# Retuned slot spacing of the small-network chain and the split of the power-table growth between the Pool and Vector engines

A Trainium2 kernel in raw Bass, reviewed for correctness before it was run.

## The reference

~~~python
import numpy as np
import jax
import jax.numpy as jnp
def _softmax(x, axis=-1):
    return jax.nn.softmax(x, axis=axis)
def _gelu(x):
    return jax.nn.gelu(x, approximate=True)
def _silu(x):
    return jax.nn.silu(x)
def _sigmoid(x):
    return jax.nn.sigmoid(x)
def _layernorm(x, axis=-1, eps=1e-05):
    m = jnp.mean(x, axis=axis, keepdims=True)
    v = jnp.var(x, axis=axis, keepdims=True)
    return (x - m) / jnp.sqrt(v + eps)
def _scatter_add(tgt, idx, src, axis=0):
    return tgt.at[idx].add(src)
def _segment_sum(src, seg, n):
    return jax.ops.segment_sum(src, seg, n)
kernel_name = 'mk_prb_d2_jaxref_r8_25bf72'
def setup_inputs(seed: int=0):
    np.random.seed(seed)
    _w = jnp.asarray
    def _L0_attn_setup():
        import jax, jax.numpy as jnp
        import numpy as np
        DEPTH, DIM, DFF, VOCAB = (4, 64, 256, 512)
        EPS = 1e-05
        def layernorm(x, w, b):
            mu = jnp.mean(x, axis=-1, keepdims=True)
            var = jnp.mean((x - mu) ** 2, axis=-1, keepdims=True)
            return (x - mu) * jax.lax.rsqrt(var + EPS) * w + b
        def sconv(x, phazor_c, last_conv_c):
            B, L, D = x.shape
            r = jnp.abs(phazor_c)
            p = jnp.tanh(r) * jnp.exp(1j * jnp.angle(phazor_c))
            prog = p[None, :] ** jnp.arange(L, dtype=jnp.float32)[:, None]
            filt_fft = jnp.fft.fft(prog, n=2 * L, axis=0)
            x_fft = jnp.fft.fft(x.astype(jnp.complex64), n=2 * L, axis=1)
            conv = jnp.fft.ifft(filt_fft[None] * x_fft, axis=1)[:, :L]
            conv = conv + last_conv_c[None, None, :] * prog[None] * p[None, None, :]
            return conv.real.astype(x.dtype)
        def _forward(x, Win, bin, ln1_w, ln1_b, phz_re, phz_im, lc_re, lc_im, sc_lin, ln2_w, ln2_b, W1, b1, W2, b2, lnl_w, lnl_b, Wout, bout):
            h = jnp.einsum('blv,dv->bld', x, Win) + bin
            def body(h, p):
                l1w, l1b, pr, pi, lr, li, scl, l2w, l2b, w1, b1_, w2, b2_ = p
                y = jax.nn.silu(layernorm(h, l1w, l1b))
                y = sconv(y, pr + 1j * pi, lr + 1j * li)
                h = h + y * scl
                y = layernorm(h, l2w, l2b)
                y = jax.nn.silu(jnp.einsum('bld,fd->blf', y, w1) + b1_)
                y = jnp.einsum('blf,df->bld', y, w2) + b2_
                return (h + y, None)
            xs = (ln1_w, ln1_b, phz_re, phz_im, lc_re, lc_im, sc_lin, ln2_w, ln2_b, W1, b1, W2, b2)
            h, _ = jax.lax.scan(body, h, xs)
            h = layernorm(h, lnl_w, lnl_b)
            return jnp.einsum('bld,vd->blv', h, Wout) + bout
        key = jax.random.key(seed)
        ks = jax.random.split(key, 20)
        f32 = jnp.float32
        inp = {}
        inp['x'] = jax.random.normal(ks[0], (2, 512, VOCAB), dtype=f32)
        inp['Win'] = jax.random.normal(ks[1], (DIM, VOCAB), dtype=f32) * VOCAB ** (-0.5)
        inp['bin'] = jnp.zeros((DIM,), f32)
        inp['ln1_w'] = jnp.ones((DEPTH, DIM), f32)
        inp['ln1_b'] = jnp.zeros((DEPTH, DIM), f32)
        ang = 2 * np.pi * jnp.arange(DIM, dtype=f32) / DIM
        mag = jnp.abs(jax.random.normal(ks[2], (DEPTH, DIM), dtype=f32))
        inp['phz_re'] = mag * jnp.cos(ang)[None]
        inp['phz_im'] = mag * jnp.sin(ang)[None]
        inp['lc_re'] = jax.random.normal(ks[3], (DEPTH, DIM), dtype=f32)
        inp['lc_im'] = jax.random.normal(ks[4], (DEPTH, DIM), dtype=f32)
        inp['sc_lin'] = jnp.ones((DEPTH, DIM), f32)
        inp['ln2_w'] = jnp.ones((DEPTH, DIM), f32)
        inp['ln2_b'] = jnp.zeros((DEPTH, DIM), f32)
        inp['W1'] = jax.random.normal(ks[5], (DEPTH, DFF, DIM), dtype=f32) * DIM ** (-0.5)
        inp['b1'] = jnp.zeros((DEPTH, DFF), f32)
        inp['W2'] = jax.random.normal(ks[6], (DEPTH, DIM, DFF), dtype=f32) * DFF ** (-0.5)
        inp['b2'] = jnp.zeros((DEPTH, DIM), f32)
        inp['lnl_w'] = jnp.ones((DIM,), f32)
        inp['lnl_b'] = jnp.zeros((DIM,), f32)
        inp['Wout'] = jax.random.normal(ks[7], (VOCAB, DIM), dtype=f32) * DIM ** (-0.5)
        inp['bout'] = jnp.zeros((VOCAB,), f32)
        return inp
    _L0_attn_in = _L0_attn_setup()
    def _L0_ffn_setup():
        import jax, jax.numpy as jnp
        import numpy as np
        H, FF = (512, 1792)
        B, S = (4, 256)
        key = jax.random.key(seed)
        ks = jax.random.split(key, 7)
        x = jax.random.normal(ks[0], (B, S, H), dtype=jnp.float32)
        gate_t = jax.random.randint(ks[1], (FF, H), -1, 2, dtype=jnp.int32)
        up_t = jax.random.randint(ks[2], (FF, H), -1, 2, dtype=jnp.int32)
        down_t = jax.random.randint(ks[3], (H, FF), -1, 2, dtype=jnp.int32)
        gate_s = jax.random.uniform(ks[4], (FF,), jnp.float32, 0.01, 0.1)
        up_s = jax.random.uniform(ks[5], (FF,), jnp.float32, 0.01, 0.1)
        down_s = jax.random.uniform(ks[6], (H,), jnp.float32, 0.01, 0.1)
        return {'x': x, 'gate_t': gate_t, 'up_t': up_t, 'down_t': down_t, 'gate_s': gate_s, 'up_s': up_s, 'down_s': down_s}
    _L0_ffn_in = _L0_ffn_setup()
    def _L1_attn_setup():
        import jax, jax.numpy as jnp
        import numpy as np
        BH = 32
        BW = 32
        key = jax.random.key(seed)
        k1, k2, k3, k4 = jax.random.split(key, 4)
        B, S, K, N = (2, 256, 512, 512)
        data = jax.random.normal(k1, (B, S, K), dtype=jnp.float32)
        weight = jax.random.normal(k2, (N, K), dtype=jnp.float32) * 0.02
        bias = jax.random.normal(k3, (N,), dtype=jnp.float32) * 0.02
        Nb, Kb = (N // BH, K // BW)
        block_on = jax.random.uniform(k4, (Nb, Kb)) < 0.3
        mask = jnp.repeat(jnp.repeat(block_on, BH, axis=0), BW, axis=1).astype(jnp.int32)
        return {'data': data, 'mask': mask, 'weight': weight, 'bias': bias}
    _L1_attn_in = _L1_attn_setup()
    def _L1_ffn_setup():
        import jax, jax.numpy as jnp
        import numpy as np
        HIDDEN = 512
        INTER = 1376
        RANK = 128
        B, S = (2, 256)
        key = jax.random.key(seed)
        ks = jax.random.split(key, 7)
        sc = 0.02
        return {'x': jax.random.normal(ks[0], (B, S, HIDDEN), dtype=jnp.float32), 'U1': jax.random.normal(ks[1], (HIDDEN, RANK), dtype=jnp.float32) * sc, 'V1': jax.random.normal(ks[2], (RANK, 2 * INTER), dtype=jnp.float32) * sc, 'U2': jax.random.normal(ks[3], (INTER, RANK), dtype=jnp.float32) * sc, 'V2': jax.random.normal(ks[4], (RANK, HIDDEN), dtype=jnp.float32) * sc, 'b1': jax.random.normal(ks[5], (2 * INTER,), dtype=jnp.float32) * sc, 'b2': jax.random.normal(ks[6], (HIDDEN,), dtype=jnp.float32) * sc}
    _L1_ffn_in = _L1_ffn_setup()
    _d = {'L0_attn_x': _L0_attn_in['x'], 'L0_attn_Win': _L0_attn_in['Win'], 'L0_attn_bin': _L0_attn_in['bin'], 'L0_attn_ln1_w': _L0_attn_in['ln1_w'], 'L0_attn_ln1_b': _L0_attn_in['ln1_b'], 'L0_attn_phz_re': _L0_attn_in['phz_re'], 'L0_attn_phz_im': _L0_attn_in['phz_im'], 'L0_attn_lc_re': _L0_attn_in['lc_re'], 'L0_attn_lc_im': _L0_attn_in['lc_im'], 'L0_attn_sc_lin': _L0_attn_in['sc_lin'], 'L0_attn_ln2_w': _L0_attn_in['ln2_w'], 'L0_attn_ln2_b': _L0_attn_in['ln2_b'], 'L0_attn_W1': _L0_attn_in['W1'], 'L0_attn_b1': _L0_attn_in['b1'], 'L0_attn_W2': _L0_attn_in['W2'], 'L0_attn_b2': _L0_attn_in['b2'], 'L0_attn_lnl_w': _L0_attn_in['lnl_w'], 'L0_attn_lnl_b': _L0_attn_in['lnl_b'], 'L0_attn_Wout': _L0_attn_in['Wout'], 'L0_attn_bout': _L0_attn_in['bout'], 'L0_ffn_gate_t': _L0_ffn_in['gate_t'], 'L0_ffn_up_t': _L0_ffn_in['up_t'], 'L0_ffn_down_t': _L0_ffn_in['down_t'], 'L0_ffn_gate_s': _L0_ffn_in['gate_s'], 'L0_ffn_up_s': _L0_ffn_in['up_s'], 'L0_ffn_down_s': _L0_ffn_in['down_s'], 'L1_attn_mask': _L1_attn_in['mask'], 'L1_attn_weight': _L1_attn_in['weight'], 'L1_attn_bias': _L1_attn_in['bias'], 'L1_ffn_U1': _L1_ffn_in['U1'], 'L1_ffn_V1': _L1_ffn_in['V1'], 'L1_ffn_U2': _L1_ffn_in['U2'], 'L1_ffn_V2': _L1_ffn_in['V2'], 'L1_ffn_b1': _L1_ffn_in['b1'], 'L1_ffn_b2': _L1_ffn_in['b2']}
    _x0 = _d['L0_attn_x']
    _d['L0_attn_x'] = jax.random.normal(jax.random.fold_in(jax.random.key(seed), 1), (4, 256, 512), dtype=_x0.dtype)
    del _x0
    return _d
def reference(L0_attn_x, L0_attn_Win, L0_attn_bin, L0_attn_ln1_w, L0_attn_ln1_b, L0_attn_phz_re, L0_attn_phz_im, L0_attn_lc_re, L0_attn_lc_im, L0_attn_sc_lin, L0_attn_ln2_w, L0_attn_ln2_b, L0_attn_W1, L0_attn_b1, L0_attn_W2, L0_attn_b2, L0_attn_lnl_w, L0_attn_lnl_b, L0_attn_Wout, L0_attn_bout, L0_ffn_gate_t, L0_ffn_up_t, L0_ffn_down_t, L0_ffn_gate_s, L0_ffn_up_s, L0_ffn_down_s, L1_attn_mask, L1_attn_weight, L1_attn_bias, L1_ffn_U1, L1_ffn_V1, L1_ffn_U2, L1_ffn_V2, L1_ffn_b1, L1_ffn_b2):
    def _L0_attn_ref(x, Win, bin, ln1_w, ln1_b, phz_re, phz_im, lc_re, lc_im, sc_lin, ln2_w, ln2_b, W1, b1, W2, b2, lnl_w, lnl_b, Wout, bout):
        import jax, jax.numpy as jnp
        import numpy as np
        DEPTH, DIM, DFF, VOCAB = (4, 64, 256, 512)
        EPS = 1e-05
        def layernorm(x, w, b):
            mu = jnp.mean(x, axis=-1, keepdims=True)
            var = jnp.mean((x - mu) ** 2, axis=-1, keepdims=True)
            return (x - mu) * jax.lax.rsqrt(var + EPS) * w + b
        def sconv(x, phazor_c, last_conv_c):
            B, L, D = x.shape
            r = jnp.abs(phazor_c)
            p = jnp.tanh(r) * jnp.exp(1j * jnp.angle(phazor_c))
            prog = p[None, :] ** jnp.arange(L, dtype=jnp.float32)[:, None]
            filt_fft = jnp.fft.fft(prog, n=2 * L, axis=0)
            x_fft = jnp.fft.fft(x.astype(jnp.complex64), n=2 * L, axis=1)
            conv = jnp.fft.ifft(filt_fft[None] * x_fft, axis=1)[:, :L]
            conv = conv + last_conv_c[None, None, :] * prog[None] * p[None, None, :]
            return conv.real.astype(x.dtype)
        def _forward(x, Win, bin, ln1_w, ln1_b, phz_re, phz_im, lc_re, lc_im, sc_lin, ln2_w, ln2_b, W1, b1, W2, b2, lnl_w, lnl_b, Wout, bout):
            h = jnp.einsum('blv,dv->bld', x, Win) + bin
            def body(h, p):
                l1w, l1b, pr, pi, lr, li, scl, l2w, l2b, w1, b1_, w2, b2_ = p
                y = jax.nn.silu(layernorm(h, l1w, l1b))
                y = sconv(y, pr + 1j * pi, lr + 1j * li)
                h = h + y * scl
                y = layernorm(h, l2w, l2b)
                y = jax.nn.silu(jnp.einsum('bld,fd->blf', y, w1) + b1_)
                y = jnp.einsum('blf,df->bld', y, w2) + b2_
                return (h + y, None)
            xs = (ln1_w, ln1_b, phz_re, phz_im, lc_re, lc_im, sc_lin, ln2_w, ln2_b, W1, b1, W2, b2)
            h, _ = jax.lax.scan(body, h, xs)
            h = layernorm(h, lnl_w, lnl_b)
            return jnp.einsum('bld,vd->blv', h, Wout) + bout
        return _forward(x, Win, bin, ln1_w, ln1_b, phz_re, phz_im, lc_re, lc_im, sc_lin, ln2_w, ln2_b, W1, b1, W2, b2, lnl_w, lnl_b, Wout, bout)
    def _L0_ffn_ref(x, gate_t, up_t, down_t, gate_s, up_s, down_s):
        import jax, jax.numpy as jnp
        import numpy as np
        H, FF = (512, 1792)
        B, S = (4, 256)
        Bb, Ss, Hh = x.shape
        x_flat = x.reshape(Bb * Ss, Hh)
        gate_w = gate_t.astype(jnp.float32) * gate_s[:, None]
        up_w = up_t.astype(jnp.float32) * up_s[:, None]
        down_w = down_t.astype(jnp.float32) * down_s[:, None]
        gate_out = x_flat @ gate_w.T
        up_out = x_flat @ up_w.T
        hidden = jax.nn.silu(gate_out) * up_out
        out_flat = hidden @ down_w.T
        return out_flat.reshape(Bb, Ss, -1)
    def _L1_attn_ref(data, mask, weight, bias):
        import jax, jax.numpy as jnp
        import numpy as np
        BH = 32
        BW = 32
        N, K = weight.shape
        Nb, Kb = (N // BH, K // BW)
        bm = mask.reshape(Nb, BH, Kb, BW).sum(axis=(1, 3)) > 0
        wb = weight.reshape(Nb, BH, Kb, BW) * bm[:, None, :, None].astype(weight.dtype)
        w = wb.reshape(N, K)
        out = jnp.einsum('bsk,nk->bsn', data, w) + bias
        return out
    def _L1_ffn_ref(x, U1, V1, U2, V2, b1, b2):
        import jax, jax.numpy as jnp
        import numpy as np
        HIDDEN = 512
        INTER = 1376
        RANK = 128
        B, S = (2, 256)
        P = jnp.einsum('bsh,hr->bsr', x, U1)
        H = jnp.einsum('bsr,rf->bsf', P, V1) + b1
        gate, up = (H[..., :INTER], H[..., INTER:])
        act = jax.nn.silu(gate) * up
        Z = jnp.einsum('bsi,ir->bsr', act, U2)
        out = jnp.einsum('bsr,rh->bsh', Z, V2) + b2
        return out
    x = L0_attn_x
    xn = _layernorm(x, axis=-1)
    x = x + _L0_attn_ref(xn, L0_attn_Win, L0_attn_bin, L0_attn_ln1_w, L0_attn_ln1_b, L0_attn_phz_re, L0_attn_phz_im, L0_attn_lc_re, L0_attn_lc_im, L0_attn_sc_lin, L0_attn_ln2_w, L0_attn_ln2_b, L0_attn_W1, L0_attn_b1, L0_attn_W2, L0_attn_b2, L0_attn_lnl_w, L0_attn_lnl_b, L0_attn_Wout, L0_attn_bout) + _L0_ffn_ref(xn, L0_ffn_gate_t, L0_ffn_up_t, L0_ffn_down_t, L0_ffn_gate_s, L0_ffn_up_s, L0_ffn_down_s)
    xn = _layernorm(x, axis=-1)
    x = x + _L1_attn_ref(xn, L1_attn_mask, L1_attn_weight, L1_attn_bias) + _L1_ffn_ref(xn, L1_ffn_U1, L1_ffn_V1, L1_ffn_U2, L1_ffn_V2, L1_ffn_b1, L1_ffn_b2)
    return x
_drawn_inputs = setup_inputs
def setup_inputs(seed=0):
    import zlib
    import numpy as np
    out = dict(_drawn_inputs(seed))
    spreads = {'L0_attn_bin': (0.0, 0.1),
     'L0_attn_ln1_w': (1.0, 0.2),
     'L0_attn_ln1_b': (0.0, 0.1),
     'L0_attn_sc_lin': (1.0, 0.2),
     'L0_attn_ln2_w': (1.0, 0.2),
     'L0_attn_ln2_b': (0.0, 0.401),
     'L0_attn_b1': (0.0, 0.482),
     'L0_attn_b2': (0.0, 0.1),
     'L0_attn_lnl_w': (1.0, 0.2),
     'L0_attn_lnl_b': (0.0, 0.1),
     'L0_attn_bout': (0.0, 0.1)}
    factors = {'L1_attn_bias': 200.0,
     'L1_ffn_U1': 8.0,
     'L1_ffn_V1': 8.0,
     'L1_ffn_U2': 8.0,
     'L1_ffn_V2': 8.0,
     'L1_ffn_b1': 8.0,
     'L1_ffn_b2': 200.0,
     'L1_attn_weight': 64.0}
    for name, (base, spread) in spreads.items():
        noise = np.random.default_rng([zlib.crc32(name.encode()), seed]).standard_normal(out[name].shape)
        drawn = base * np.exp(spread * noise) if base else spread * noise
        out[name] = jnp.asarray(drawn.astype(out[name].dtype))
    for name, factor in factors.items():
        out[name] = (out[name] * factor).astype(out[name].dtype)
    return out
~~~

## The kernel before

This version passed the check below.

Parts that the change does not touch are left out, as marked.

~~~python
from contextlib import ExitStack
import concourse.bass as bass
from concourse import mybir
F32 = mybir.dt.float32
F32R = mybir.dt.float32r
F16 = mybir.dt.float16
I32 = mybir.dt.int32
ALU = mybir.AluOpType
ACT = mybir.ActivationFunctionType
AX = mybir.AxisListType
P = 128
NTOK, D = 1024, 512
NBLK = 2
BT = NTOK // NBLK
TPB = BT // P
KT = D // P
SEQ = 256
SPB = BT // SEQ
DEPTH, DIM, DFF = 4, 64, 256
FH = DFF // P
FF = 1792
FT = FF // P
INTER, RANK = 1376, 128
IT = -(-INTER // P)
MB = 32
EPS = 1e-5
SEED = 1597463007.0
NSTAGE = 6
RING = 6
DPIECES = 4
EARLY = (("ident", P), ("sign", 1), ("gate_s", FT), ("up_s", FT), ("re", DEPTH), ("im", DEPTH),
         ("lc_p", DEPTH), ("lc_q", DEPTH), ("scl", DEPTH), ("ln1_w", DEPTH), ("ln1_b", DEPTH),
         ("ln2_w", DEPTH), ("ln2_b", DEPTH), ("lnl_w", 1), ("lnl_b", 1), ("b1", DEPTH * FH),
         ("fb_gate", IT), ("fb_up", IT))
LATE = (("win", KT * DIM), ("w2", DEPTH * FH * DIM), ("twoeye", DIM), ("blockones", P))
def columns(parts):
    at, n = {}, 0
    for name, width in parts:
        at[name] = n
        n += width
    return at, n
EARLY_AT, N_EARLY = columns(EARLY)
LATE_AT, N_LATE = columns(LATE)
def chunks_of(total):
    return [(c, min(c + D, total)) for c in range(0, total, D)]
V1_CHUNKS = chunks_of(2 * INTER)
U2_CHUNKS = chunks_of(IT * RANK)
def build_order():
    def ln_big(layer, b):
        return ([("stats", layer, b, t) for t in range(TPB)] + [("root", layer, b, 0, TPB)]
                + [("norm", layer, b, t) for t in range(TPB)])
    def chain(b):
        jobs = [(0, [("win", b), ("ln", b)]), (LN_SLOTS, [("scale", b)])]
        for l in range(DEPTH):
            jobs += [(1, [("t1", b, l)]), (1, [("scan", b, l)]), (SCAN_SLOTS, [("z", b, l), ("ln", b)]),
                     (LN_SLOTS, [("scale", b)]), (1, [("t3", b, l)]), (1, [("low", b)]), (LOW_SLOTS, [("w1", b, l)]),
                     (ACT_SLOTS, [("w2", b, l), ("ln", b)]), (LN_SLOTS, [("scale", b)])]
        jobs += [(1, [("tf", b)]), (1, [("low", b)]), (LOW_SLOTS, [("wo", b, 0), ("wo", b, 1)]),
                 (1, [("wo", b, 2), ("wo", b, 3)])]
        return jobs
    slots = []
    for b in range(NBLK):
        for f in range(FT):
            slots += [[("gate", b, f)], [("up", b, f)]]
        for t in range(TPB):
            slots += [[("down", b, t, q)] for q in range(DPIECES)]
    n_slots = len(slots)
    after = [[] for _ in slots]
    first_b = n_slots // 2
    up_at = lambda b, f: b * first_b + 2 * f + 1
    for f in range(FT):
        if f + 2 < FT:
            after[up_at(0, f) - 1].append(("cast", "gate", f + 2))
            after[up_at(0, f)].append(("cast", "up", f + 2))
        after[up_at(0, f)].append(("cast", "down", f))
    for i in range(POOL_GROWTHS, GROWTHS):
        after[2 * (i - POOL_GROWTHS) + 1].append(("grow", i))
    after[2 * (GROWTHS - POOL_GROWTHS)].append(("lower",))
    for t in range(TPB):
        after[int(CHAIN_START[0]) + 1 + t].append(("xt", 1, t))
    after[12].append(("xbias", 0))
    after[16].append(("xbias", 1))
    for i in range(DEPTH * DFF // D):
        after[3 + i].append(("cast", "W1", i))
    after[20].append(("cast", "Wout", 0))
    last = {}
    for b in range(NBLK):
        s = CHAIN_START[b]
        for distance, job in chain(b):
            s += distance
            after[int(s)] += job
        last[b] = int(s)
    for k in range(KT):
        after[first_b - 6 + k].append(("cast", "mask", k))
    after[first_b - 1].append(("maskones",))
    after[first_b + 1].append(("cast", "U1", 0))
    for i in range(len(V1_CHUNKS)):
        after[up_at(1, 2 * i + 1) + 1].append(("cast", "V1", i))
    for i in range(len(U2_CHUNKS)):
        after[up_at(1, FT - 1) + 1 + i].append(("cast", "U2", i))
    for k in range(KT):
        after[min(last[1] + 1 + k, n_slots - 1)].append(("cast", "w", k))
    order = [("seed",)]
    for t in range(TPB + 3):
        if t < TPB:
            order += [("stats", 0, 0, t), ("root", 0, 0, t, 1)]
        if 1 <= t <= TPB:
            order.append(("norm", 0, 0, t - 1))
        if 2 <= t <= TPB + 1:
            order.append(("xt", 0, t - 2))
        if 2 <= t <= 3:
            order.append(("cast", ("gate", "up")[t - 2], 0))
        if 3 <= t:
            order.append(("first", t - 3))
    order += [("cast", k, 1) for k in ("gate", "up")] + [("rows",)]
    order += [("grow", i) for i in range(POOL_GROWTHS - 2)] + ln_big(0, 1)
    order += [("grow", i) for i in range(POOL_GROWTHS - 2, POOL_GROWTHS)]
    ln1 = ln_big(1, 0)
    ln1_at = max(last[0], first_b - 1)
    for s in range(n_slots):
        order += slots[s] + after[s]
        k = s - ln1_at
        if 1 <= k <= 3:
            order += ln1[3 * (k - 1):3 * k]
        elif 4 <= k < 4 + TPB:
            order.append(("yt", 0, k - 4))
        if s - first_b - 2 * FT >= DPIECES and (s - first_b - 2 * FT) % DPIECES == 1:
            order.append(("stats", 1, 1, (s - first_b - 2 * FT) // DPIECES - 1))
    assert ln1_at + 4 + TPB <= n_slots and last[1] < n_slots
    order += [("u1", 0), ("stats", 1, 1, TPB - 1), ("cast", "V2", 0)]
    ln1 = ln_big(1, 1)[TPB:]
    for i in range(IT):
        order.append(("hidden", 0, i))
        if i < len(ln1):
            order.append(ln1[i])
        elif i < len(ln1) + TPB:
            order.append(("yt", 1, i - len(ln1)))
    order += [("attn", 0, 0), ("hidden_end", 0), ("attn", 0, 1), ("zcopy", 0), ("ybias", 0)]
    order += [("u1", 1), ("out", 0, 0), ("out", 0, 1), ("attn", 0, 2), ("out", 0, 2), ("attn", 0, 3),
              ("out", 0, 3)]
    order += [("hidden", 1, i) for i in range(IT)]
    order += [("attn", 1, 0), ("ybias", 1), ("hidden_end", 1), ("attn", 1, 1), ("zcopy", 1)]
    order += [("out", 1, 0), ("out", 1, 1), ("attn", 1, 2), ("out", 1, 2), ("attn", 1, 3), ("out", 1, 3)]
    return order
CHAIN_START = (1.0, 6.0)
LN_SLOTS, SCAN_SLOTS, LOW_SLOTS, ACT_SLOTS = 2.0, 2.0, 0.6, 1.6
POOL_GROWTHS = 6
GROWTHS = SEQ.bit_length() - 1
def cast_by_act(kind, i):
    return i == 0 and kind != "down"
def place_psum(order):
    where, turns, n = {}, [0] * (RING + 2), 0
    open_bank = None
    def take(key, bank=None):
        nonlocal n
        if bank is None:
            n += n % RING == open_bank
            bank = n % RING
            n += 1
        turns[bank] += 1
        where[key] = (bank, turns[bank])
    for f in ("gate", "up"):
        take((f, 0, 0))
    for step in order:
        kind = step[0]
        if step[1:] == (0, 0) and kind in ("gate", "up"):
            continue
        if kind in ("xt", "yt", "t1", "t3", "tf", "wo", "maskones", "gate", "up", "u1"):
            take(step)
        elif kind == "down":
            key = ("down", *step[1:3])
            if step[3] == 0:
                take(key)
            open_bank = where[key][0] if step[3] < DPIECES - 1 else None
        elif kind == "w1":
            for half in range(FH):
                take((*step, half))
        elif kind == "hidden":
            take(("hgate", *step[1:]))
            take(("hup", *step[1:]))
        elif kind == "attn":
            take(step, RING + 1 if step[2] == 0 else None)
        elif kind == "hidden_end":
            take(("zsum", step[1]), RING)
    return where
def two_layers(nc: bass.Bass, x, gate, up, down, mask, weight, v1, u2, u1, v2, params, params2, wide64,
               rows, rows64, out):
    order = build_order()
    psum_at = place_psum(order)
    casts = [s[1:] for s in order if s[0] == "cast"]
    ternary = {e: [c for c in casts if c[0] in ("gate", "up", "down") and (cast_by_act(*c) == (e == "act"))]
               for e in ("act", "dve")}
    general = [c for c in casts if c[0] in ("U1", "V1", "U2", "w", "V2", "W1", "Wout")]
    source = {"gate": gate, "up": up, "down": down, "mask": mask, "w": weight}
    with ExitStack() as ctx:
        def sb(name, shape, dt=F32, at=ctx):
            return at.enter_context(nc.sbuf_tensor(name, shape, dt))
        def sem(name):
            return ctx.enter_context(nc.semaphore(name))
        def overlay(first, second):
            size = lambda group: sum(w * (2 if dt == F16 else 4) for _, w, dt in group)
            small, large = sorted((first, second), key=size)
            with ExitStack() as s:
                tiles = {n: s.enter_context(nc.sbuf_tensor(n, [P, w], dt)) for n, w, dt in small}
            tiles |= {n: ctx.enter_context(nc.sbuf_tensor(n, [P, w], dt)) for n, w, dt in large}
            return tiles
        X = sb("X", [P, NTOK // P, D])
        XN = sb("XN", [P, TPB, D])
        stage = sb("stage", [P, NSTAGE, D], I32)
        early, late = sb("early", [P, N_EARLY]), sb("late", [P, N_LATE])
        W1h, W1l = sb("W1h", [P, DEPTH * DFF], F32R), sb("W1l", [DIM, DEPTH * DFF], F32R)
        Wouth, Woutl = sb("Wouth", [P, D], F32R), sb("Woutl", [DIM, D], F32R)
        onesr = sb("onesr", [1, P], F32R)
        bc = sb("bc", [P, 4, D])
        rowh, rowl = (sb(n, [1, DEPTH + 1, DIM], F32R) for n in ("rowh", "rowl"))
        r0 = overlay([("XT", KT * BT, F32), ("xh0", KT * BT, F16), ("xl0", KT * BT, F16)],
                     [("yh0", KT * BT, F32R), ("yl0", KT * BT, F32R)])
        r5 = overlay([("xh1", KT * BT, F16), ("xl1", KT * BT, F16)], [("U2h", IT * RANK, F32R)])
        r6 = overlay([(f"uscan{b}", BT, F32) for b in range(NBLK)],
                     [(f"xs{b}", BT, F32R) for b in range(NBLK)])
        r1 = overlay([("gatew", FT * D, F16), ("upw", FT * D, F16)],
                     [("V1h", FT * D // 2, F32R), ("V1l", FT * D // 2, F32R)])
        r2 = overlay([("hidh", FT * BT, F16), ("hidl", FT * BT, F16)],
                     [("yh1", KT * BT, F32R), ("yl1", KT * BT, F32R),
                      ("acth", 2 * BT, F32R), ("actl", 2 * BT, F32R)])
        r3 = overlay([("downw", FT * D, F16)],
                     [("V2h", D, F32R), ("V2l", D, F32R), ("ph", BT, F32R), ("pl", BT, F32R),
                      ("zh", BT, F32R), ("zl", BT, F32R)])
        U2l = sb("U2l", [P, IT * RANK], F32R)
        mini = []
        for b in range(NBLK):
            mini += [(f"lno{b}", TPB * P, F32), (f"ymini{b}", BT, F32),
                     (f"yff{b}", FH * BT, F32)]
        r4 = overlay(mini + [("rot", DEPTH * 2 * (SEQ + 1), F32)],
                     [("Wh", KT * D, F32R), ("Wl", KT * D, F32R)])
        U1h, U1l = sb("U1h", [P, KT * RANK], F32R), sb("U1l", [P, KT * RANK], F32R)
        silu = sb("silu", [P, 2, BT])
        hid = sb("hid", [P, 2, BT])
        tmp = sb("tmp", [P, D])
        st = sb("st", [P, TPB, 6])
        mv = sb("mv", [P, TPB, 2])
        mvs = [sb(f"mvs{b}", [P, TPB, 2]) for b in range(NBLK)]
        var = [sb(f"var{i}", [P, TPB]) for i in range(NBLK + 1)]
        root = [sb(f"root{i}", [P, TPB]) for i in range(NBLK + 1)]
        cen = sb("cen", [P, TPB, DIM])
        powers = sb("powers", [P, 2, TPB])
        pz = sb("pz", [P, 8, DEPTH])
        scan0 = sb("scan0", [P, DEPTH])
        rad = sb("rad", [P, DEPTH])
        msum = sb("msum", [P, KT * D // MB])
        m01 = sb("m01", [P, KT * D // MB])
        tile = lambda group, name, a: group[name][:].rearrange("p (a n) -> p a n", a=a)
        XT = tile(r0, "XT", KT)
        xh = [tile(r0, "xh0", KT), tile(r5, "xh1", KT)]
        xl = [tile(r0, "xl0", KT), tile(r5, "xl1", KT)]
        yh = [tile(r0, "yh0", KT), tile(r2, "yh1", KT)]
        yl = [tile(r0, "yl0", KT), tile(r2, "yl1", KT)]
        codes = {"gate": tile(r1, "gatew", FT), "up": tile(r1, "upw", FT), "down": tile(r3, "downw", FT)}
        hidh, hidl = tile(r2, "hidh", FT), tile(r2, "hidl", FT)
        acth, actl = tile(r2, "acth", 2), tile(r2, "actl", 2)
        lno = [tile(r4, f"lno{b}", TPB) for b in range(NBLK)]
        ymini = [r4[f"ymini{b}"][:] for b in range(NBLK)]
        uscan = [r6[f"uscan{b}"][:] for b in range(NBLK)]
        xs = [r6[f"xs{b}"][:] for b in range(NBLK)]
        yff = [tile(r4, f"yff{b}", FH) for b in range(NBLK)]
        rot_t = r4["yff0"][:].rearrange("p (l c t) -> p l c t", l=DEPTH, c=2)
        rot = r4["rot"][:].rearrange("p (l c t) -> p l c t", l=DEPTH, c=2)
        Wh, Wl = tile(r4, "Wh", KT), tile(r4, "Wl", KT)
        split = {"U1": (U1h[:], U1l[:]), "V1": (r1["V1h"][:], r1["V1l"][:]),
                 "U2": (r5["U2h"][:], U2l[:]), "V2": (r3["V2h"][:], r3["V2l"][:]),
                 "w": (r4["Wh"][:], r4["Wl"][:]), "W1": (W1h[:], W1l[:]), "Wout": (Wouth[:], Woutl[:])}
        ph, pl, zh, zl = (r3[n][:] for n in ("ph", "pl", "zh", "zl"))
        def col(name, i=0, n=1):
            tile, at = (early, EARLY_AT[name]) if name in EARLY_AT else (late, LATE_AT[name])
            return tile[:, at + i:at + i + n]
        ident, twoeye = col("ident", 0, P), col("twoeye", 0, DIM)
        winT = col("win", 0, KT * DIM).rearrange("p (k d) -> p k d", k=KT)
        w2T = col("w2", 0, DEPTH * FH * DIM).rearrange("p (l h d) -> p l h d", l=DEPTH, h=FH)
        DOWN_S, BOUT, BIAS1, BIAS2 = range(4)
        banks = [ctx.enter_context(nc.psum_tensor(f"bank{i}", [P, D], F32)) for i in range(RING + 2)]
        h = [banks[RING + b][:, 0:TPB * DIM].rearrange("p (t d) -> p t d", t=TPB) for b in range(NBLK)]
        x_in = [sem(f"x_in{t}") for t in range(NTOK // P)]
        prm_in, late_in, bc_in, row64_in = sem("prm_in"), sem("late_in"), sem("bc_in"), sem("row64_in")
        stage_in = [sem(f"stage_in{i}") for i in range(NSTAGE)]
        full = [sem(f"psum_full{i}") for i in range(RING + 2)]
        dve_chain, pool_chain = sem("dve_chain"), sem("pool_chain")
        xn_ready = sem("xn_ready")
        xt_hi, xt_lo = sem("xt_hi"), sem("xt_lo")
        yt_hi, yt_lo = sem("yt_hi"), sem("yt_lo")
        x_biased, y_biased = sem("x_biased"), sem("y_biased")
        codes_ready = {"act": sem("codes_act"), "dve": sem("codes_dve")}
        part_hi, part_lo = sem("part_hi"), sem("part_lo")
        masked = sem("masked")
        mask_on = sem("mask_on")
        silu_ready = sem("silu_ready")
        hid_ready = sem("hid_ready")
        hid_hi, hid_lo = sem("hid_hi"), sem("hid_lo")
        h_full = [sem(f"h_full{b}") for b in range(NBLK)]
        ln_ready = [sem(f"ln_ready{b}") for b in range(NBLK)]
        y_ready = [sem(f"y_ready{b}") for b in range(NBLK)]
        z_ready = [sem(f"z_ready{b}") for b in range(NBLK)]
        ff_ready = [sem(f"ff_ready{b}") for b in range(NBLK)]
        size_ready, rad_ready = sem("size_ready"), sem("rad_ready")
        tables_ready = sem("tables_ready")
        p_hi, p_lo, z_hi, z_lo = sem("p_hi"), sem("p_lo"), sem("z_hi"), sem("z_lo")
        out_ready, out_done = sem("out_ready"), sem("out_done")
        down_read = sem("down_read")
        wo_added = [sem(f"wo_added{b}") for b in range(NBLK)]
        act_used = sem("act_used")
        low_ready = [sem(f"low_ready{b}") for b in range(NBLK)]
        row_ready = sem("row_ready")
        var_ready = [sem(f"var_ready{i}") for i in range(NBLK + 1)]
        root_ready = [sem(f"root_ready{i}") for i in range(NBLK + 1)]
        def wait_full(eng, key):
            bank, turn = psum_at[key]
            eng.wait_ge(full[bank], turn)
        def released(key):
            kind, b, *rest = key if len(key) > 1 else (*key, 0)
            at = b * TPB + (rest[0] if rest else 0) + 1
            return {
                "xt": lambda: (xt_hi, at),
                "yt": lambda: (yt_lo, at),
                "t1": lambda: (y_ready[b], 2 * rest[0] + 1),
                "t3": lambda: (y_ready[b], 2 * rest[0] + 2),
                "tf": lambda: (y_ready[b], 2 * DEPTH + 1),
                "w1": lambda: (ff_ready[b], FH * rest[0] + rest[1] + 1),
                "wo": lambda: (wo_added[b], rest[0] + 1),
                "gate": lambda: (silu_ready, unit(b, rest[0]) + 1),
                "up": lambda: (hid_ready, unit(b, rest[0]) + 1),
                "down": lambda: (down_read, at),
                "maskones": lambda: (mask_on, 1),
                "u1": lambda: (p_lo, b + 1),
                "hgate": lambda: (silu_ready, unit1(b, rest[0]) + 1),
                "hup": lambda: (hid_ready, unit1(b, rest[0]) + 1),
                "zsum": lambda: (z_lo, b + 1),
                "attn": lambda: (out_ready, at),
            }[kind]()
        tenant = {v: k for k, v in psum_at.items()}
        def wait_bank(pe, key):
            bank, turn = psum_at[key]
            if turn > 1:
                pe.wait_ge(*released(tenant[bank, turn - 1]))
        def bank_of(key):
            return banks[psum_at[key][0]]
        def full_of(key):
            return full[psum_at[key][0]]
        def landed(eng, cast):
# ... lines 348 to 597 left out
        def _(act):
            def hidden_hi(n):
# ... lines 600 to 604 left out
                else:
                    b, i = divmod(n - NBLK * FT, IT)
                    K = rows_of(i)
# ... lines 608 to 611 left out
            for step in order:
# ... lines 613 to 671 left out
                elif kind == "hidden":
                    _, b, i = step
                    n = unit1(b, i)
                    K = rows_of(i)
# ... lines 676 to 687 left out
        def _(dve):
# ... lines 689 to 696 left out
            for step in order:
# ... lines 698 to 724 left out
                elif kind == "yt":
# ... lines 726 to 729 left out
                    emit(dve.tensor_tensor(yl[b][:, :, c], src, yh[b][:, :, c].bitcast(F32),
                                           ALU.subtract), yt_lo)
                elif kind == "grow" and step[1] >= POOL_GROWTHS:
                    if step[1] == POOL_GROWTHS:
                        dve.wait_ge(tables_ready, 1)
                    known, grown, part, nth = growth(step[1])
# ... lines 736 to 854 left out
                elif kind == "hidden":
                    _, b, i = step
                    n = unit1(b, i)
                    K = rows_of(i)
# ... lines 859 to 877 left out
        def _(pool):
# ... lines 879 to 891 left out
            for step in order:
# ... lines 893 to 901 left out
                elif kind == "grow" and step[1] == 0:
# ... lines 903 to 915 left out
                    link(pool.tensor_tensor(scan0[:], c0, c1, ALU.add))
                if kind == "grow" and step[1] < POOL_GROWTHS:
                    known, grown, part, nth = growth(step[1])
                    link(pool.tensor_tensor(grown, known, nth(0), ALU.mult))
# ... lines 920 to 922 left out
                    last = pool.tensor_tensor(grown[:, :, 1, :], grown[:, :, 1, :], part[:, :, 0, :],
                                              ALU.add)
                    if step[1] == POOL_GROWTHS - 1:
                        last.then_inc(tables_ready, 1)
                    else:
# ... lines 928 to 954 left out
                elif kind == "hidden":
                    n = unit1(step[1], step[2])
                    K = rows_of(step[2])
# ... lines 958 to 960 left out
                elif kind == "cast" and step[1:] in general:
# ... lines 962 to 965 left out
                    K = DIM if step[1] in ("W1", "Wout") else P
                    pool.tensor_tensor(lo[0:K, c0:c1], stage[0:K, slot(step[1:]), 0:c1 - c0].bitcast(F32),
                                       hi[0:K, c0:c1].bitcast(F32), ALU.subtract).then_inc(part_lo, 1)
def kernel(**inputs):
# ... lines 970 to 973 left out
    A = {k[8:]: v for k, v in a.items() if k.startswith("L0_attn_")}
# ... lines 975 to 1006 left out
    arrays = {
# ... lines 1008 to 1018 left out
        "wide64": np.tile(np.concatenate([A["W1"].transpose(2, 0, 1).reshape(DIM, DEPTH * DFF),
# ... lines 1020 to 1025 left out
    for name, value in arrays.items():
        value = np.ascontiguousarray(value)
        feeds[f"in_{name}"] = value
        args.append(nc.dram_tensor(f"in_{name}", value.shape, mybir.dt.from_np(value.dtype),
                                   kind="ExternalInput").ap())
    out = nc.dram_tensor("out_x", (NTOK // P, P, D), F32, kind="ExternalOutput").ap()
# ... lines 1032 to 1035 left out
~~~

## The change

The small four-layer network runs as a chain of short jobs placed between the slots of the large ternary feed-forward network. The change starts both chains later (slots 3 and 12). It also gives each layer norm, scan, low-part copy and activation more slots, so that an engine rarely waits for a chain result that is not ready. One more doubling of the scan's power table moves to the Pool engine, which leaves the Vector engine a single growth before the lowering step.

~~~diff
--- before.py
+++ after.py
@@ -141,11 +141,11 @@
     order += [("hidden", 1, i) for i in range(IT)]
     order += [("attn", 1, 0), ("ybias", 1), ("hidden_end", 1), ("attn", 1, 1), ("zcopy", 1)]
     order += [("out", 1, 0), ("out", 1, 1), ("attn", 1, 2), ("out", 1, 2), ("attn", 1, 3), ("out", 1, 3)]
     return order
-CHAIN_START = (1.0, 6.0)
-LN_SLOTS, SCAN_SLOTS, LOW_SLOTS, ACT_SLOTS = 2.0, 2.0, 0.6, 1.6
-POOL_GROWTHS = 6
+CHAIN_START = (3, 12)
+LN_SLOTS, SCAN_SLOTS, LOW_SLOTS, ACT_SLOTS = 2.2, 3.0, 2.0, 2.4
+POOL_GROWTHS = 7
 GROWTHS = SEQ.bit_length() - 1
 def cast_by_act(kind, i):
     return i == 0 and kind != "down"
 def place_psum(order):
~~~

## The check

The check is the build for the chip, then a run in the instruction-level simulator with its race detector on. The run must end, and the outputs must be finite and agree with the reference within bounds. The ways it can end:

A. it passes
B. a data race: two accesses to the same memory (SBUF, PSUM or DRAM) that nothing orders, a PSUM bank conflict among them
C. a semaphore race: a wait that different increments can meet, or an increment or clear that is not ordered with a wait and can change what the wait sees
D. deadlock or hang: instructions wait on each other for ever, whether the build finds the cycle, the simulator stops, or the run times out
E. NaN or inf turns up in an output or on the way
F. wrong values: finite, but they differ from the reference by more than the check allows
G. a read of memory that was never written or still holds another tile's data, or an access out of bounds
H. the build refuses the kernel: no space, an operand or instruction that the hardware rules do not allow, or a check of the builder such as low-precision accumulation
I. the chip stops the program with an error

## The review, before the run

All engines walk one list from `build_order`, so the question is which fixed positions still agree with the moved chain.

**Slot arithmetic.** FT=14, TPB=4 and DPIECES=4 give 28+16=44 slots per block, so `n_slots`=88 and `first_b`=44. One layer of the chain now takes 1+1+3+2.2+1+1+2+2.4+2.2=15.8 slots, against 12.2 before. The whole chain takes 2.2+63.2+5=70.4, so `last[0]`=73 and `last[1]`=82; before they were 55 and 60. Both parts of `assert ln1_at + 4 + TPB <= n_slots and last[1] < n_slots` hold (81<=88, 82<88), so the build goes on.

**X of block 1, the least trusted place.** The second-layer statistics of block 0 follow `ln1_at = max(last[0], first_b - 1)`, so they move with the chain to slots 74 and 75, after `wo` at 72 and 73. The statistics of block 1 do not move. They sit where `(s - first_b - 2 * FT) % DPIECES == 1`, at slots 77, 81 and 85 for tiles 0, 1 and 2, and tile 3 follows in the tail.

Chain 1 reaches its last `scale` at 77.4, `tf` at 78.4, `low` at 79.4, `wo` 0 and 1 at 81.4, and `wo` 2 and 3 at 82.4. So `("stats", 1, 1, 0)` stands at slot 77 and `("wo", 1, 0)` at slot 81. Tile 1 just escapes, because `after[81]` is appended before its statistics. Tiles 2 and 3 are also in order. Before the change `wo` of block 1 ended at slot 60, well ahead of 77.

The reference normalises x plus both branches. Tile 0 of block 1 therefore gets its mean and variance from X without the small network's output, while its later `norm` reads the complete X.

The size is not small. Before `wo`, X has variance near 3.8 (1 from x, about 2.8 from the ternary network), and `wo` adds about 1. The reciprocal root is then about 12% too large on 128 of 1024 tokens. The block-sparse branch has weights near 1.28 over about 154 live inputs, an output spread near 16, so errors of 2 to 3 are expected there.

**Wrong values or a hang.** This depends on the hidden `stats` and `down` code. If the Vector engine orders its work on X through its running chain, the order is legal and only the numbers are wrong. If `stats` waits explicitly on `wo_added[1]`, or `down` of block 1 does, the Vector engine waits for work that comes later in its own list, and the run hangs. `emit(..., sem)` looks like a counting chain helper, and `down` precedes `wo` in block 0 but followed it in block 1. Both favour generic ordering.

**Checked and found safe.**
- Growth: `GROWTHS`=8. Pool does 0 to 6, and growth 6 raises `tables_ready`. The Vector engine waits at `step[1] == POOL_GROWTHS`, which is 7. Growth 7 is at slot 1, `lower` at 2, and the first scan at 7.
- `rot_t` lies in `yff0` with room for 128 terms, which growth 7 needs; the first `w1` is at slot 16.
- `XT`: `win` of block 0 is at slot 3, `xt` of block 1 at slots 4 to 7, and `win` of block 1 at 12.
- `Wh`/`Wl` over the mini buffers: `w` casts at slots 83 to 86, after the last `wo` at 82.
- W1 casts at slots 3 and 4 and Wout at 20 precede their uses; `xbias` at 12 and 16 precedes every add into X.
- `mv` reuse: block 0's norms finish at slot 76, and `yt` of tile 0 precedes the new statistics at 77.
- PSUM: `place_psum` recomputes turns from the new order and skips the open `down` bank. The five takes at slots 80 to 82 fit the other five banks, assuming each is released in its own step.
- Cast order changes (`w` now follows `U2`), but the cast lists are rebuilt from `order`.
- No new shape, dtype or tile appears.

Chances: A 3%, B 5%, C 2%, D 25%, E 1%, F 62%, G 1%, H 1%, I 0%.

Forecast: F

## The result

The version gave wrong values.

~~~text
output 0 (4, 256, 512): relative error 1.153e-01 (under 2e-2 is asked for); farthest at (2, 30, 498): -1920.6470947265625 for -1349.783203125
~~~

## The repair

A later version passed the same check. Against the failing version:

~~~diff
--- before.py
+++ after.py
@@ -111,29 +111,31 @@
         if 2 <= t <= 3:
             order.append(("cast", ("gate", "up")[t - 2], 0))
         if 3 <= t:
             order.append(("first", t - 3))
     order += [("cast", k, 1) for k in ("gate", "up")] + [("rows",)]
     order += [("grow", i) for i in range(POOL_GROWTHS - 2)] + ln_big(0, 1)
     order += [("grow", i) for i in range(POOL_GROWTHS - 2, POOL_GROWTHS)]
     ln1 = ln_big(1, 0)
     ln1_at = max(last[0], first_b - 1)
+    stats_done = 0
     for s in range(n_slots):
         order += slots[s] + after[s]
         k = s - ln1_at
         if 1 <= k <= 3:
             order += ln1[3 * (k - 1):3 * k]
         elif 4 <= k < 4 + TPB:
             order.append(("yt", 0, k - 4))
-        if s - first_b - 2 * FT >= DPIECES and (s - first_b - 2 * FT) % DPIECES == 1:
-            order.append(("stats", 1, 1, (s - first_b - 2 * FT) // DPIECES - 1))
+        if s >= last[1] and first_b + 2 * FT + DPIECES * (stats_done + 1) < s:
+            order.append(("stats", 1, 1, stats_done))
+            stats_done += 1
     assert ln1_at + 4 + TPB <= n_slots and last[1] < n_slots
-    order += [("u1", 0), ("stats", 1, 1, TPB - 1), ("cast", "V2", 0)]
+    order += [("u1", 0)] + [("stats", 1, 1, t) for t in range(stats_done, TPB)] + [("cast", "V2", 0)]
     ln1 = ln_big(1, 1)[TPB:]
     for i in range(IT):
         order.append(("hidden", 0, i))
         if i < len(ln1):
             order.append(ln1[i])
         elif i < len(ln1) + TPB:
             order.append(("yt", 1, i - len(ln1)))
     order += [("attn", 0, 0), ("hidden_end", 0), ("attn", 0, 1), ("zcopy", 0), ("ybias", 0)]
     order += [("u1", 1), ("out", 0, 0), ("out", 0, 1), ("attn", 0, 2), ("out", 0, 2), ("attn", 0, 3),
~~~

## Which parts matter

Each of these was run through the same check:

- only the part of the repair at lines 120 to 120 (from `for s in range(n_slots):`) of the failing version: gave wrong values, as before

## Why

**The fault.** The change moves the chain of block 1. The first three second-layer statistics of block 1 stay at slot numbers counted from block 1's `down` pieces:

`if s - first_b - 2 * FT >= DPIECES and (s - first_b - 2 * FT) % DPIECES == 1:`

With FT=14, TPB=4 and DPIECES=4, `first_b` is 44 and `n_slots` is 88. The condition holds at slots 77, 81 and 85, for tiles 0, 1 and 2. Tile 3 follows after the loop. Nothing in the condition reads `last[1]`.

With `CHAIN_START = (3, 12)` and the new spacings, one layer takes 15.8 slots. Chain 1 runs from 12 to 82.4: its last `scale` is at 77.4, `tf` at 78.4, `low` at 79.4. `wo` 0 and 1 come at 81.4, and `wo` 2 and 3 at 82.4. Truncated, `last[1]` is 82; before the change it was 60.

So `("stats", 1, 1, 0)` stands at slot 77 and `("wo", 1, 0)` at slot 81. Tile 1 is in order, because `order += slots[s] + after[s]` runs before the condition at slot 81. Tiles 2 and 3 are in order too. The mean and variance of tile 0 are therefore taken from X without the small network's output, while its `norm` after the loop reads the complete X.

**The message.** Index (2, 30) is token 2*256+30 = 542, which is 4*128+30. By the layout `(NTOK // P, P, D)` that is tile 4, or tile 0 of block 1, the only tile whose order broke.

X lacking part of its variance gives a reciprocal root that is too large. The second feed-forward network multiplies `silu(gate)` by `up`, so for large gates its output grows roughly with the square of that scale. The reported pair has the ratio 1920.6/1349.8 = 1.42, whose root is about 1.19. That is above the 12% that the review's rough variances, 4.8 against 3.8, give, but in the same direction.

**The repair.** The cure is the new condition, with its counter:

`if s >= last[1] and first_b + 2 * FT + DPIECES * (stats_done + 1) < s:`

Its first half puts every statistic of block 1 behind the last `wo`. Its second half keeps each tile behind its own `down` pieces. At these constants tile 0 goes to slot 82, tile 1 to 83, tile 2 to 85, and tile 3 stays after the loop. This corrects the data that is read; it does not silence the check. With the old constants the same condition gives 77, 81 and 85 again.

The counter is needed because the old modulo test, merely gated by `last[1]`, would skip tiles 0 and 1, whose slots 77 and 81 lie before 82. The line `stats_done = 0` alone was run and still gave wrong values, as expected of a name that nothing else reads. The new tail line emits only tile 3 here, as before; it matters when fewer than three tiles fit in the loop.

`POOL_GROWTHS = 7` and the new spacings are not altered by the repair, which passes. The growth split is therefore not the fault.

**Not settled.** The other parts of the repair alone are not run. The bodies of `stats`, `down` and `wo` are left out. The message names only the farthest element and does not define its relative error, so no run shows that the other tiles were right.

## On a chip

Yes: the order of work is fixed when the kernel is built, so a chip would take the same incomplete mean and variance for that tile and return wrong numbers. This rests on `build_order` in the code and on the simulated run, which ended with wrong values and not with a race; no chip run is shown.

## The review in hindsight

The review named the cause and the letter. The deciding step was to compute both positions and compare them: "`("stats", 1, 1, 0)` stands at slot 77 and `("wo", 1, 0)` at slot 81". It also saw that block 0 follows `last[0]` while block 1 follows nothing, and that tile 1 just escapes. The farthest element lies in exactly the tile it singled out.

It kept a hang at 25% because the `stats` and `down` bodies are left out. The run ended with values, so no engine waited there for work later in its own list.

One real flaw is the size of the error. "errors of 2 to 3 are expected there" looks only at the block-sparse branch. The farthest element is off by about 571. The printed factors show why: U1, V1, U2 and V2 are each scaled by 8, which gives the second feed-forward network an output spread of some hundreds, and the product `silu(gate) * up` roughly squares the scale error. The forecast did not depend on this.

## What to carry to other kernels

When a change moves or stretches one chain in a hand-built order, recompute the positions of everything that reads the chain's result, and look for readers placed by a fixed formula instead of by the chain's end. Here the block 0 reader followed `last[0]` and stayed behind its `wo`, while the block 1 reader used a modulo of the slot number and broke. A reader that comes too early can still be properly synchronised: this run reported finite wrong values, not a race. An assert that the chain ends inside the slot list does not show that its readers come after it.
